# A change to a kernel

A Trainium2 kernel in raw Bass. Each change is traced through the code before it is run; then its result is given, and at the end why.

## The inputs

From the reference program:

~~~python
kernel_name = 'mk_xattn_seq_d2_seqx_r2_f949a3'
~~~

The reference program's inputs, by name, type and shape:

~~~text
x: float32 [8, 100, 640]
ctx_2048: float32 [8, 722, 1024]
fside_S_0: float32 [100]
L0_xattn_Wq: float32 [640, 640]
L0_xattn_Wk: float32 [640, 1024]
L0_xattn_Wv: float32 [640, 1024]
L0_xattn_Wk_ip: float32 [640, 1024]
L0_xattn_Wv_ip: float32 [640, 1024]
L0_xattn_Wo: float32 [640, 640]
L0_xattn_bo: float32 [640]
L1_xattn_Wq: float32 [640, 640]
L1_xattn_Wk: float32 [1024, 640]
L1_xattn_Wv: float32 [1024, 640]
L1_xattn_Wk_ip: float32 [1024, 640]
L1_xattn_Wv_ip: float32 [1024, 640]
L1_xattn_Wout: float32 [640, 640]
L1_xattn_bout: float32 [640]
~~~

## The kernel

This version passes the check below. Parts that the changes do not touch are left out, as marked.

~~~python
from contextlib import ExitStack
import concourse.bass as bass
import numpy as np
from concourse import mybir
ALU = mybir.AluOpType
ACT = mybir.ActivationFunctionType
AX = mybir.AxisListType
F32 = mybir.dt.float32
F32R = mybir.dt.float32r
F16 = mybir.dt.float16
BF16 = mybir.dt.bfloat16
I32 = mybir.dt.int32
P = 128
B, S, C, CC = 8, 100, 640, 1024
TOK = 722
H, D = 20, 32
TEXT = 77
IP = TOK - TEXT
LAYERS = 2
HG = P // D
G = H // HG
KT = CC // P
CT = C // P
NT = 6
ODD = IP - (NT - 1) * P
ODDS = B * ODD
TW = ODDS + B * TEXT
TT = 5
IPO = 96
KW = IPO + IP
SW = KW + 1
N0, N1 = 323, 322
MAXW = IPO + N0
ROWSTEP = 512 - IPO
Q4 = HG * S
QPW = G * Q4 + 32
QHW = G * S + 32
VS = 2 * D + 2
PW = Q4 + 32
MT = B * S // 2
STEPS = B * G
QK = KT // 4
QW = QK * C
CB = 10400
ORDER = (0, 2, 1, 3)
SC = float(D) ** -0.5
SEM = 0.5
TINY = 1e-30
VSC = 2.0 ** -25
TOP = 2.0 ** 14
TOPQ = 2.0 ** 2
SHIFT = 2.0 ** 12
EXP_BITS = 0x7F800000
LOWEST = -3.0e38
POOL_LOW = (1, 3, 5)
def ip_cols(j):
    return (0, P) if j == 0 else (IPO + ODD + (j - 1) * P, IPO + ODD + j * P)
def xattn_pair_kernel(nc, ctx_d, text_d, x_d, w_d, wq_d, wo_d, bias_d, mask_d, const_d, sel_d, kd, qd, vd, cd, out_d):
    with ExitStack() as stack:
        def sb(name, shape, dt):
            return stack.enter_context(nc.sbuf_tensor(name, shape, dt))
        def psum(name, shape, dt=F32):
            return stack.enter_context(nc.psum_tensor(name, shape, dt))
        def sem(name):
            return stack.enter_context(nc.semaphore(name))
        w_hl = sb("w_hl", [P, 2, 2, KT, C], F16)
        cbuf = sb("cbuf", [P, 2, CB], F16)
        raw = sb("raw", [P, KT * TW], F32)
        t_hl = sb("t_hl", [P, 2, KT, TW], F16)
        qo = sb("qo", [P, CT, B * S], F32)
        extra = sb("extra", [P, CT * MT], F32)
        def c_part(b, m):
            return cbuf[:, b, m * KT * IP:(m + 1) * KT * IP].rearrange("p (k t) -> p k t", k=KT)
        ctx_raw = raw[:, 0:KT * IP].rearrange("p (k t) -> p k t", k=KT)
        text_raw = raw[:, :].rearrange("p (k t) -> p k t", k=KT)
        slots = [cbuf[:, 1, 2 * n * QW:2 * (n + 1) * QW].bitcast(F32) for n in range(4)]
        wq = cbuf[:, 0, 0:2 * CT * C].bitcast(F32).rearrange("p (k n) -> p k n", k=CT)
        x_late = cbuf[:, 0, 2 * CT * C:2 * CT * (C + MT)].bitcast(F32).rearrange("p (c t) -> p c t", c=CT)
        x_first = extra[:, :].rearrange("p (c t) -> p c t", c=CT)
        wo = (raw[:, 0:CT * C].rearrange("p (k n) -> p k n", k=CT), wq)
        x_raw = raw[:, CT * C:CT * (C + MT)].rearrange("p (c t) -> p c t", c=CT)
        xq = ((x_first, x_late), (x_first, x_raw))
        sizes = [2 * (NT + 1) * HG * VS // 2, 3 * Q4, 2 * HG * D, IP + 1, C, NT * PW, QHW, HG * KW,
                 QPW, G * TEXT]
        ends = [int(e) for e in np.cumsum([0] + sizes)]
# ... lines 86 to 91 left out
        acc = acc[0:S].rearrange("s (b h d) -> s b h d", b=2, h=HG)
        khl = khl.bitcast(F16)[:, 0:2 * IP].rearrange("p (m t) -> p m t", m=2)
        p_hi, p_lo = (pp[:, m * NT * PW // 2:(m + 1) * NT * PW // 2].bitcast(F16).rearrange("p (t q) -> p t q", t=NT)
                      for m in range(2))
# ... lines 96 to 102 left out
        vt = [arena[:, text_w + 2 * kt_w + n * vt_w:text_w + 2 * kt_w + (n + 1) * vt_w].bitcast(F16)
              .rearrange("p (h v) -> p h v", v=VS) for n in range(2)]
        semq = [raw[0:S, n * IP:(n + 1) * IP] for n in range(2)]
        ti = raw[:, 2 * IP:3 * IP]
        sem_lo = [raw[0:S, 3 * IP + n * SW // 2:3 * IP + (n + 1) * SW // 2].bitcast(BF16) for n in range(2)]
        junk = raw[0:S, 3 * IP + SW:3 * IP + SW + (IP + 1) // 2].bitcast(BF16)[:, 0:IP]
        sem_hi = sb("sem_hi", [S, 2, SW], F32R)
        const = sb("const", [P, P], F32)
        ident = const[:, 0:P]
        ident16 = sb("ident16", [P, P], F16)
        ident_r = sb("ident_r", [S, S], F32R)
        bias = sb("bias", [P, LAYERS, CT], F32)
        mask = sb("mask", [S, LAYERS], F32)
        mx = sb("mx", [S, 2, HG], F32)
        mxh = sb("mxh", [S, P + 4 * HG], F16)
# ... lines 118 to 144 left out
        st = psum("st", [P, 2, 512])
        pv = psum("pv", [P, 2, 512])
        const_in, ready, sel_in = sem("const_in"), sem("ready"), sem("sel_in")
        x_in, wq_in, wo_in = (sem("x_in0"), sem("x_in1")), sem("wq_in"), sem("wo_in")
        text_in, t_parts, t_chain, t_high, t_scaled = (sem("text_in"), sem("t_parts"), sem("t_chain"), sem("t_high"),
                                                       sem("t_scaled"))
        t_low = (sem("t_low_even"), sem("t_low_odd"))
        w_in = [sem(f"w_in{n}") for n in range(4)]
        w_parts, w_chain, w_high, w_low = sem("w_parts"), sem("w_chain"), sem("w_high"), sem("w_low")
        ctx_in, ctx_parts, ctx_chain, ctx_high, ctx_scaled = (sem("ctx_in"), sem("ctx_parts"), sem("ctx_chain"),
                                                              sem("ctx_high"), sem("ctx_scaled"))
        ctx_low = (sem("ctx_low_even"), sem("ctx_low_odd"))
        c_out, c_load = (sem("c_out0"), sem("c_out1")), (sem("c_load0"), sem("c_load1"))
        bank_full, bank_free = (sem("bank_full0"), sem("bank_full1")), (sem("bank_free0"), sem("bank_free1"))
        kt_high, kt_low, kt_out = sem("kt_high"), sem("kt_low"), (sem("kt_out0"), sem("kt_out1"))
        vt_high, vt_low, vt_out = sem("vt_high"), sem("vt_low"), (sem("vt_out0"), sem("vt_out1"))
        tile_pads, odd_unit_ok, odd_at, odd_scaled, odd_placed = (sem("tile_pads"), sem("odd_unit_ok"), sem("odd_at"),
                                                                  sem("odd_scaled"), sem("odd_placed"))
        q_parts, q_chain, q_hi_ok, q_lo_ok, qw_out = (sem("q_parts"), sem("q_chain"), sem("q_hi_ok"), sem("q_lo_ok"),
                                                      sem("qw_out"))
        qp_in, kp_in, vt_in = ((sem(f"{n}0"), sem(f"{n}1")) for n in ("qp_in", "kp_in", "vt_in"))
        kthl_in = sem("kthl_in")
        row_full, row_free = sem("row_full"), sem("row_free")
        k_full, k_high, k_low, kw_out = sem("k_full"), sem("k_high"), sem("k_low"), sem("kw_out")
        v_full, v_high, v_low = sem("v_full"), sem("v_high"), sem("v_low")
        units_ok, scale_steps, row_scale, back_ok, zeroed, pads = (sem("units_ok"), sem("scale_steps"), sem("row_scale"),
                                                                   sem("back_ok"), sem("zeroed"), sem("pads"))
        probs, semq_ok, sem_ok, mxh_ok = sem("probs"), sem("semq_ok"), sem("sem_ok"), sem("mxh_ok")
        s_full, p_high, p_low = sem("s_full"), sem("p_high"), (sem("p_low_dve"), sem("p_low_pool"))
        pv_tile, pv_read, norm, o_sum = sem("pv_tile"), sem("pv_read"), sem("norm"), sem("o_sum")
        y_out = sem("y_out")
        def need(eng, s, n):
            if n > 0:
                eng.wait_ge(s, n)
        def split_done(eng, r):
            for s in ctx_low:
                eng.wait_ge(s, (r + 1) * KT // 2)
        def on_pool(j):
            return j in POOL_LOW
        def low_done(eng, u, j):
            if j < 0:
                u, j = u - 1, j + NT
            if u >= 0:
                mine = [t for t in range(NT) if on_pool(t) == on_pool(j)]
                eng.wait_ge(p_low[on_pool(j)], u * len(mine) + mine.index(j) + 1)
        first_use = []
        for l in range(LAYERS):
            first_use += [("out", l - 1, 0, c) for c in range(CT)] if l else []
            first_use += [("q", l, 0, c) for c in range(CT)]
# ... lines 194 to 197 left out
            first_use += [("vt", l, t, c) for t in range(TT) for c in range(2)] + [("odd", l, 0, c) for c in range(2)]
        first_use += [("out", LAYERS - 1, half, c) for half in range(2) for c in range(CT)]
        USE = {name: n for n, name in enumerate(first_use)}
        def bank_ready(eng, *name):
            n = USE[name]
            need(eng, bank_free[n % 2], n // 2)
            return banks[n % 2], bank_full[n % 2]
        def bank_filled(eng, *name):
            n = USE[name]
            eng.wait_ge(bank_full[n % 2], n // 2 + 1)
            return banks[n % 2], bank_free[n % 2]
        def bank_done(eng, *name):
            n = USE[name]
            eng.wait_ge(bank_free[n % 2], n // 2 + 1)
        row_names = []
        for l in range(LAYERS):
            row_names += [("oT", STEPS - 1)] if l else []
            row_names += [("w", l, 0)] + ([] if l else [("text",)]) + [("w", l, 1), ("w", l, 2)]
# ... lines 216 to 218 left out
            for i in range(B):
                for g in range(G):
# ... lines 221 to 226 left out
                    if u + 1 < (l + 1) * STEPS:
                        row_names += [("max", u + 1, h) for h in range(HG)] + [("shift", u + 1)]
        row_names.append(("oT", LAYERS * STEPS - 1))
        ROW = {name: n for n, name in enumerate(row_names)}
        def row_ready(eng, *name):
            need(eng, row_free, ROW[name])
        def row_filled(eng, *name):
            eng.wait_ge(row_full, ROW[name] + 1)
        def row_done(eng, *name):
            eng.wait_ge(row_free, ROW[name] + 1)
        def placed(n, each):
            return each * (n // 2 + 1)
        def q_rows(r):
            return qo[:, :, r % B * S:(r % B + 1) * S]
        def q_col(g, h):
            return (h * G + g) * S
        def exists(u, l):
            return u < (l + 1) * STEPS
        block = stack.enter_context(nc.Block())
        @block.sync
        def _(sp):
            def place_q(r):
                sp.wait_ge(q_lo_ok, r + 1)
                if r >= 2:
                    sp.wait_ge(qp_in[r % 2], placed(r - 2, 48))
                    sp.wait_ge(s_full, NT * G * (r - 1))
                sp.dma_start(qd[r % 2], qhl[:, :, 0:G * S]).then_inc(qw_out, 16)
# ... lines 254 to 257 left out
            def place_k(n):
                b, g = n // G % B, n % G
                sp.wait_ge(k_low, 2 * n + 2)
                sp.dma_start(kd[b, g, :, :, IPO:KW], khl).then_inc(kw_out, 16)
                sp.wait_ge(kw_out, 16 * (n + 1))
                need(sp, s_full, NT * (n - 1))
                for m, part in enumerate((0, 0, 1)):
                    sp.dma_start(kp[m * D:(m + 1) * D, n % 2],
                                 kd[b, g, :, part].rearrange("(h d) t -> d h t", h=HG)).then_inc(kp_in[n % 2], 16)
            def place_vt(n):
                b, g = n // G % B, n % G
                need(sp, pv_tile, NT * (n - 1))
                sp.dma_start(vst[0:TEXT, n % 2, 0], vd[b * TEXT:(b + 1) * TEXT, g * HG:(g + 1) * HG]
                             ).then_inc(vt_in[n % 2], 16)
            def place_odd(r):
                b = r % B
                need(sp, odd_scaled, r)
                sp.dma_start(odd_in[IPO:IPO + ODD, :], odd_v[b * ODD:(b + 1) * ODD, :]).then_inc(odd_at, 16)
            def place_kt(i):
                if i:
                    row_done(sp, "logit", i - 1)
                for m in range(2):
                    sp.dma_start(kthl[:, m], kd[i, :, :, m, 0:TEXT].rearrange("g p t -> p g t")).then_inc(kthl_in, 16)
            sp.dma_start(const[:], const_d).then_inc(const_in, 16)
            sp.dma_start(bias[:], bias_d).then_inc(const_in, 16)
            sp.dma_start(mask[:], mask_d).then_inc(const_in, 16)
            sp.dma_start(x_first, x_d[0]).then_inc(x_in[0], 16)
            sp.dma_start(wq, wq_d[0]).then_inc(wq_in, 16)
            sp.dma_start(raw[:], text_d).then_inc(text_in, 16)
            sp.dma_start(x_late, x_d[1]).then_inc(x_in[1], 16)
            for s in t_low:
                sp.wait_ge(s, KT // 2)
            sp.dma_start(raw[:, 0:KT * IP], ctx_d[0]).then_inc(ctx_in, 16)
            for l in range(LAYERS):
                for g in range(G):
                    sp.wait_ge(kt_low, 2 * (G * l + g) + 2)
                    for m in range(2):
                        sp.dma_start(kd[:, g, :, m, 0:IPO].rearrange("b p t -> p b t"),
                                     kt[g % 2][:, m]).then_inc(kt_out[g % 2], 16)
                for t in range(TT):
                    n = min(P, B * TEXT - t * P)
                    sp.wait_ge(vt_low, 2 * (TT * l + t) + 2)
# ... lines 300 to 321 left out
                        if i < B - 1:
                            if g == 1 and l:
                                place_kt(i + 1)
                            if g == 2:
                                place_q(r + 1)
                            if g == 3:
                                place_odd(r + 1)
                        if exists(u + 2, l):
                            place_k(u + 2)
            for half in range(2):
                for c in range(CT):
                    bank_done(sp, "out", 1, half, c)
                    sp.dma_start(out_d[half][:, c], xq[1][half][:, c, :]).then_inc(y_out, 16)
            sp.wait_ge(y_out, 16 * 2 * CT)
        @block.tensor
        def _(pe):
            def linear(weight, src, *name):
                _, _, half, c = name
                bank, full = bank_ready(pe, *name)
                for k in range(CT):
                    mm = nc.tensor.matmul(bank[:, 0:MT], weight[:, k, c * P:(c + 1) * P], src[:, k],
                                          start=(k == 0), stop=(k == CT - 1))
                mm.then_inc(full, 1)
            def q_tile(l, half, c):
                if c == 0:
                    pe.wait_ge(wq_in, 16 * (l + 1))
                    if l:
                        for t in range(CT):
                            bank_done(pe, "out", 0, half, t)
                    else:
                        pe.wait_ge(x_in[half], 16)
                linear(wq, xq[l][half], "q", l, half, c)
            def out_tile(l, half, c):
                if c == 0:
                    row_done(pe, "oT", (l + 1) * STEPS - 1 - (0 if half else STEPS // 2))
                    if half == 0:
                        pe.wait_ge(wo_in, 16 * (l + 1))
                        pe.wait_ge(v_low, 2 * (l + 1) * STEPS)
                linear(wo[l], qo[:, :, half * MT:(half + 1) * MT], "out", l, half, c)
            def pairs(out, x, w, ks=range(KT), each_k=None):
                for k in ks:
                    if each_k:
                        each_k(k)
                    for m, (a, b) in enumerate(((0, 0), (0, 1), (1, 0))):
                        mm = nc.tensor.matmul(out, x[a](k), w[b](k), start=(k == 0 and m == 0),
                                              stop=(k == KT - 1 and m == 2))
                return mm
            def text_weights(v, a, b):
                return [lambda k, m=m: tw[:, m, v, k, a:b] for m in range(2)]
            def ip_weights(v, a, b):
                return [lambda k, m=m: w_hl[:, m, v, k, a:b] for m in range(2)]
            def texts(a, b):
                return [lambda k, m=m: t_hl[:, m, k, a:b] for m in range(2)]
            def ips(r, a, b):
                return [lambda k, m=m: c_part(r % 2, m)[:, k, a:b] for m in range(2)]
            def turn(src, chain, n, *name):
                pe.wait_ge(chain, n)
                row_ready(pe, *name)
                nc.tensor.transpose(rows[:, 0, 0:P], src[:, 0:1].to_broadcast([P, P]), ident).then_inc(row_full, 1)
            def weight_turn(l, m):
                turn(ws, w_chain, 5 * (4 * l + m) + 1, "w", l, m)
# ... lines 383 to 393 left out
            def vt_unit(l, t):
                if t == 0:
                    pe.wait_ge(w_low, 16 * l + 8)
                for c in range(2):
                    bank, full = bank_ready(pe, "vt", l, t, c)
                    a = ODDS + t * P
                    b = min(a + P, TW)
                    pairs(bank[0:b - a, 0:C // 2], texts(a, b), text_weights(1, c * C // 2, (c + 1) * C // 2)
                          ).then_inc(full, 1)
            def odd_unit(l):
                pe.wait_ge(w_low, 16 * (l + 1))
                pe.wait_ge(k_low, 2 * l * STEPS + 2)
                for c in range(2):
                    bank, full = bank_ready(pe, "odd", l, 0, c)
                    pairs(bank[:, 0:C // 2], texts(0, P), ip_weights(1, c * C // 2, (c + 1) * C // 2)
                          ).then_inc(full, 1)
            def context_ready(r, k):
                if r < B:
                    pe.wait_ge(ctx_low[k % 2], r * (KT // 2) + k // 2 + 1)
                elif k == 0:
                    pe.wait_ge(c_load[r % 2], placed(r % B, 16))
            def k_part(n, c, half):
                r, g = n // G, n % G
                if half == 0:
                    need(pe, v_low, 2 * (n - 1) + c + 1 if n % STEPS else 0)
                a, w = (0, N0) if c == 0 else (N0, N1)
                ks = range(half * KT // 2, (half + 1) * KT // 2)
                each = (lambda k: context_ready(r, k)) if g == 0 and c == 0 else None
                mm = pairs(banks[c][:, 0:w], ip_weights(0, g * P, (g + 1) * P), ips(r, a, a + w), ks, each)
                if half:
                    mm.then_inc(k_full, 1)
            def v_tile(n, t):
# ... lines 426 to 431 left out
                if t >= 4:
                    mm.then_inc(v_full, 1)
            def max_scores(n, h):
                r, g = n // G, n % G
                if h == 0:
                    pe.wait_ge(kp_in[n % 2], placed(n, 48))
                    if g == 0:
                        pe.wait_ge(qp_in[r % 2], placed(r, 48))
                row_ready(pe, "max", n, h)
                q = qp[0:IPO, r % 2, q_col(g, h):q_col(g, h) + P]
# ... lines 442 to 444 left out
            def max_turn(n):
                pe.wait_ge(mxh_ok, 2 * n + 2)
                row_ready(pe, "shift", n)
                for h in range(HG):
                    mm = nc.tensor.transpose(rows_h[:, h * S:(h + 1) * S], mxh[:, 4 * h:4 * h + P], ident16[0:S, 0:S])
                mm.then_inc(row_full, 1)
# ... lines 451 to 470 left out
            def weigh(u, j):
                low_done(pe, u, j)
                if j == 0:
                    pe.wait_ge(v_low, 2 * u + 2)
                    pe.wait_ge(vt_in[u % 2], placed(u, 16))
                    pe.wait_ge(odd_placed, 2 * u + 2)
                    need(pe, pv_read, u)
# ... lines 478 to 484 left out
            def o_turn(u):
                pe.wait_ge(o_sum, u + 1)
                row_ready(pe, "oT", u)
                nc.tensor.transpose(rows[:, 0, 0:S], acc[:, 0].rearrange("s h d -> s (h d)"),
                                    ident[0:S, 0:S]).then_inc(row_full, 1)
# ... lines 490 to 499 left out
            def turn_probs(i):
                pe.wait_ge(probs, 5 * i + 5)
                row_ready(pe, "pT", i)
                nc.tensor.transpose(rows[:, 0, 0:S], pr[:], ident[0:S, 0:S]).then_inc(row_full, 1)
            def text_ip(i):
# ... lines 505 to 508 left out
                cut = 512 - IPO
                for c, at, (s, e) in ((0, IPO, (0, cut)), (1, 0, (cut, IP))):
                    mm = pairs(rows[0:b - a, c, at:at + e - s], texts(a, b), ips(B + i, s, e))
                mm.then_inc(row_full, 1)
            def semantic(i):
                row_done(pe, "pT", i)
                row_ready(pe, "semq", i)
                cut = 512 - IPO
                for c, at, (s, e) in ((0, IPO, (0, cut)), (1, 0, (cut, IP))):
                    mm = nc.tensor.matmul(rows[0:S, c, at:at + e - s], pT[:], ti[0:TEXT, s:e], start=True, stop=True)
                mm.then_inc(row_full, 1)
            def window(l, i, g):
# ... lines 521 to 531 left out
                if l == 0 and g == 1 and i < B - 1:
                    turn(cs, ctx_chain, 5 * (i + 1) + 1, "ctx", i + 1)
                if more:
                    v_tile(n, 2)
# ... lines 536 to 584 left out
            def first_step(l):
                u = l * STEPS
                for h in range(HG):
                    max_scores(u, h)
                max_turn(u)
# ... lines 590 to 602 left out
            vt_unit(0, 0)
            turn(cs, ctx_chain, 1, "ctx", 0)
            vt_unit(0, 1), vt_unit(0, 2)
            weight_turn(0, 3)
# ... lines 607 to 666 left out
                out_tile(1, 1, c)
        @block.scalar
        def _(act):
            def load_quarter(l, n):
                if l or n >= 4:
                    if n >= 4:
                        act.wait_ge(w_low, 16 * l + n - 3)
                    else:
                        act.wait_ge(v_full, 2 * STEPS)
                        act.wait_ge(c_out[1], 16 * B // 2)
                w, q = ORDER[n // 4], n % 4
                act.dma_start(slots[n % 4], w_d[l * 4 + w][:, q * QW:(q + 1) * QW]).then_inc(w_in[n % 4], 16)
            def split_weight(l, m):
                act.wait_ge(w_chain, 5 * (4 * l + m) + 5)
                for q in range(4):
                    a = q * QK
                    out = tw[:, 0, m] if m < 2 else w_hl[:, 0, m - 2]
                    nc.scalar.activation(out[:, a:a + QK, :].rearrange("p k c -> p (k c)"), slots[q], ACT.Copy,
                                         scale=wscale[:, ORDER[m]:ORDER[m] + 1]).then_inc(w_high, 1)
                    if q and m < 3:
                        load_quarter(l, 4 * m + 3 + q)
                if m < 3:
                    load_quarter(l, 4 * m + 7)
            def split_text(k):
                if k % 2:
                    act.wait_ge(t_scaled, k // 2 + 1)
                nc.scalar.activation(t_hl[:, 0, k, :], text_raw[:, k, :], ACT.Copy,
                                     scale=1.0 if k % 2 else ts[:, 4:5]).then_inc(t_high, 1)
            def split_context(r, k):
                if k % 2:
                    act.wait_ge(ctx_scaled, r * (KT // 2) + (k // 2 + 1))
                nc.scalar.activation(c_part(r % 2, 0)[:, k, :], ctx_raw[:, k, :], ACT.Copy,
                                     scale=1.0 if k % 2 else csb[:, r, 0:1]).then_inc(ctx_high, 1)
            def load_context(r):
                split_done(act, r - 1)
                act.dma_start(raw[:, 0:KT * IP], ctx_d[r]).then_inc(ctx_in, 16)
            def store_context(r):
                split_done(act, r)
                act.dma_start(cd[r], cbuf[:, r % 2, 0:2 * KT * IP]).then_inc(c_out[r % 2], 16)
            def fetch_context(i):
                act.wait_ge(c_out[i % 2], placed(i, 16))
                act.dma_start(cbuf[:, i % 2, 0:2 * KT * IP], cd[i]).then_inc(c_load[i % 2], 16)
            def q_tile(l, half, c):
                bank, free = bank_filled(act, "q", l, half, c)
                nc.scalar.activation(qo[:, c, half * MT:(half + 1) * MT], bank[:, 0:MT], ACT.Copy).then_inc(free, 1)
            def q_split(r):
                act.wait_ge(q_chain, 5 * (r // B) + 5)
                need(act, qw_out, 16 * r)
                if r > B:
                    row_done(act, "logit", r - B - 1)
                nc.scalar.activation(qhl[:, 0, 0:G * S].rearrange("p (g q) -> p g q", g=G), q_rows(r),
                                     ACT.Copy, scale=qs[:, 4:5]).then_inc(q_hi_ok, 1)
# ... lines 719 to 729 left out
            def vt_unit(l, t):
                n = min(P, B * TEXT - t * P)
                for c in range(2):
                    bank, _ = bank_filled(act, "vt", l, t, c)
                    if c == 0 and t >= 2:
                        act.wait_ge(vt_out[t % 2], 16 * (3 if t % 2 == 0 else 2) * l + 16 * (t // 2))
                    nc.scalar.activation(vt[t % 2][0:n, c * H // 2:(c + 1) * H // 2, 0:D],
                                         bank[0:n, 0:C // 2].rearrange("p (h d) -> p h d", d=D), ACT.Copy,
                                         scale=VSC).then_inc(vt_high, 1)
            def odd_unit(l):
                act.wait_ge(odd_unit_ok, l + 1)
                need(act, odd_at, 16 * l * B)
                for c in range(2):
                    bank, free = bank_filled(act, "odd", l, 0, c)
                    nc.scalar.activation(odd_v[:, c * C // 2:(c + 1) * C // 2], bank[0:ODDS, 0:C // 2], ACT.Copy,
                                         scale=oinv[0:ODDS, :]).then_inc(free, 1)
            def k_unit(n, c):
                act.wait_ge(k_full, 2 * n + (c + 1))
                if c == 0:
                    need(act, kw_out, 16 * n)
                a, w = (0, N0) if c == 0 else (N0, N1)
                nc.scalar.activation(khl[:, 0, a:a + w], banks[c][:, 0:w], ACT.Copy, scale=VSC).then_inc(k_high, 1)
            def v_unit(n, c):
                act.wait_ge(v_full, 2 * n + (c + 1))
                if c == 0:
                    need(act, pv_tile, NT * (n - 1))
# ... lines 756 to 761 left out
            def exps(u, j):
                r = u // G
                act.wait_ge(s_full, u * NT + (j + 1))
                low_done(act, u, j - 3)
                need(act, pv_tile, (u - 1) * NT + j + 1)
                if j == 0:
                    act.wait_ge(row_scale, r + 1)
                scale = rs[:, r % 2, 4:5] if j == 0 else rs[:, r % 2, 1:2]
                nc.scalar.activation(p_hi[:, j, 0:Q4], st[:, j % 2, 0:Q4], ACT.Exp, scale=scale)
                nc.scalar.activation(prob[:, j % 3, :], st[:, j % 2, 0:Q4], ACT.Exp, scale=scale).then_inc(p_high, 1)
            def o_turn(u):
                row_filled(act, "oT", u)
                i, g = u // G % B, u % G
                nc.scalar.activation(qo[:, g, i * S:(i + 1) * S], rows[:, 0, 0:S], ACT.Copy).then_inc(row_free, 1)
            def logits(i):
                r = B + i
                row_filled(act, "logit", i)
                act.wait_ge(probs, i * 5 + 2)
                nc.scalar.activation(pr[:, 0:TEXT], rows[0:S, 0, 0:TEXT], ACT.Exp, bias=sm[:, 1:2],
                                     scale=rs[0:S, r % 2, 0:1]).then_inc(row_free, 1)
            def semantic(i):
                act.wait_ge(semq_ok, i + 1)
                if i >= 2:
                    act.wait_ge(s_full, NT * G * (B + i - 1))
                nc.scalar.activation(sem_hi[:, i % 2, IPO:KW], semq[i % 2], ACT.Copy).then_inc(sem_ok, 1)
            def window(l, i, g):
# ... lines 788 to 791 left out
                def split():
                    for k in splits:
                        split_context(r + 1, k)
                        break
                if u % STEPS and more:
                    k_unit(n, 1)
                exps(u, 0)
                if l == 0 and i < B - 1 and g == 1:
                    act.wait_ge(ctx_chain, 5 * (r + 1) + 5)
                    if r >= 1:
                        act.wait_ge(c_out[(r + 1) % 2], placed(r - 1, 16))
                    else:
                        act.wait_ge(w_low, 16)
                split()
                exps(u, 1)
                if l == 0 and g == 3 and i < B - 1:
                    store_context(r + 1)
                    if i < B - 2:
                        load_context(r + 2)
                    else:
                        act.dma_start(wo[0], wo_d[0]).then_inc(wo_in, 16)
                        act.dma_start(x_raw, x_d[1]).then_inc(x_in[1], 16)
                if l == 0 and g == 0 and i == 1:
                    act.dma_start(x_first, x_d[0]).then_inc(x_in[0], 16)
                if l == 0 and g == 0 and i == B - 1:
                    act.wait_ge(c_out[0], 16 * B // 2)
                    act.dma_start(wq, wq_d[1]).then_inc(wq_in, 16)
                if l and g == 4 and i < B - 1:
                    act.wait_ge(v_full, 2 * (u + 1))
                    if i < B - 2:
                        fetch_context(i + 2)
                    else:
                        act.dma_start(wo[1], wo_d[1]).then_inc(wo_in, 16)
                split()
                exps(u, 2)
                if l and i < B - 1 and g == 2:
                    logits(i + 1)
                exps(u, 3)
                if u % STEPS:
                    o_turn(u - 1)
                if more:
                    v_unit(n, 0)
# ... lines 834 to 857 left out
            q_tile(0, 1, 0), q_tile(0, 1, 1)
            q_tile(0, 1, 2), q_tile(0, 1, 3), q_tile(0, 1, 4)
            split_weight(0, 2)
            vt_unit(0, 0)
            act.wait_ge(ctx_chain, 5)
            for k in range(KT):
                split_context(0, k)
            vt_unit(0, 1), vt_unit(0, 2), vt_unit(0, 3)
            split_weight(0, 3)
            store_context(0)
            load_context(1)
            vt_unit(0, 4)
            for c in range(2):
                bank_done(act, "vt", 0, TT - 1, c)
            q_split(0)
            act.wait_ge(kt_out[0], 96)
            act.wait_ge(vt_out[0], 48)
            k_unit(0, 0), k_unit(0, 1)
            odd_unit(0)
            act.wait_ge(pads, 1)
# ... lines 878 to 893 left out
            for c in range(CT):
                q_tile(1, 1, c)
            fetch_context(0)
            split_weight(1, 2)
            kt_unit(1, 0), kt_unit(1, 1), kt_unit(1, 2)
            split_weight(1, 3)
            act.wait_ge(w_low, 32)
            fetch_context(1)
            kt_unit(1, 3), kt_unit(1, 4)
            for t in range(TT):
# ... lines 904 to 921 left out
        def _(pool):
            def clear_tiles(l):
                for n in range(2):
                    nc.gpsimd.memset(kt[n].rearrange("p m b t -> p (m b t)"), 0.0)
                for n in range(2):
                    last = nc.gpsimd.memset(vt[n].rearrange("p h v -> p (h v)"), 1.0)
                last.then_inc(tile_pads, 1)
# ... lines 929 to 943 left out
            def scale_text(k):
                nc.gpsimd.tensor_tensor(text_raw[:, k, :], text_raw[:, k, :], ts[:, 4:5].to_broadcast([P, TW]),
                                        ALU.mult).then_inc(t_scaled, 1)
            def split_text(k):
                pool.wait_ge(t_high, k + 1)
                nc.gpsimd.tensor_tensor(t_hl[:, 1, k, :], text_raw[:, k, :], t_hl[:, 0, k, :],
                                        ALU.subtract).then_inc(t_low[1], 1)
            def scale_context(r, k):
                if k == 1:
                    pool.wait_ge(ctx_chain, r * 5 + 5)
                nc.gpsimd.tensor_tensor(ctx_raw[:, k, :], ctx_raw[:, k, :], csb[:, r, 0:1].to_broadcast([P, IP]),
                                        ALU.mult).then_inc(ctx_scaled, 1)
            def split_context(r, k):
                pool.wait_ge(ctx_high, r * KT + (k + 1))
                nc.gpsimd.tensor_tensor(c_part(r % 2, 1)[:, k, :], ctx_raw[:, k, :], c_part(r % 2, 0)[:, k, :],
                                        ALU.subtract).then_inc(ctx_low[1], 1)
            def scale_odd(r):
                pool.wait_ge(odd_at, 16 * (r + 1))
                pool.wait_ge(row_scale, r + 1)
                nc.gpsimd.tensor_tensor(odd_sc, odd_in[:], rs[:, r % 2, 6:7].to_broadcast([P, C]),
                                        ALU.mult).then_inc(odd_scaled, 1)
# ... lines 965 to 973 left out
            def prob_low(u, j):
                pool.wait_ge(p_high, u * NT + j + 1)
                nc.gpsimd.tensor_tensor(p_lo[:, j, 0:Q4], prob[:, j % 3, :], p_hi[:, j, 0:Q4],
                                        ALU.subtract).then_inc(p_low[1], 1)
# ... lines 978 to 1014 left out
            for k in range(1, KT, 2):
                split_context(0, k)
            for l in range(LAYERS):
                if l:
                    row_filled(pool, "oT", STEPS - 1)
# ... lines 1020 to 1033 left out
        def _(dve):
            def turned_max(ap, *name):
                row_filled(dve, *name)
                nc.vector.tensor_reduce(ap[:, 1:2], rows[:, 0, 0:P], AX.X, ALU.max).then_inc(row_free, 1)
                row_done(dve, *name)
# ... lines 1039 to 1047 left out
            def weight_part(l, n):
                dve.wait_ge(w_in[n % 4], 16 * (4 * l + n // 4 + 1))
                nc.vector.tensor_reduce(wparts[:, n // 4 % 2, n % 4:n % 4 + 1], slots[n % 4], AX.X, ALU.max,
                                        apply_absolute_value=True).then_inc(w_parts, 1)
            def weight_max(l, m):
                dve.wait_ge(w_parts, 16 * l + 4 * m + 4)
                if l or m:
                    dve.wait_ge(w_chain, 5 * (4 * l + m))
                nc.vector.tensor_reduce(ws[:, 0:1], wparts[:, m % 2], AX.X, ALU.max).then_inc(w_chain, 1)
            def weight_scale(l, m):
                w = ORDER[m]
                turned_max(ws, "w", l, m)
                scale_chain(ws, w_chain, 5 * (4 * l + m), wscale[:, w:w + 1], winv[:, w:w + 1])
            def weight_low(l, n):
                m, a = n // 4, n % 4 * QK
                w = ORDER[m]
                dve.wait_ge(w_high, 16 * l + n + 1)
                dst = [tw[:, p, m] if m < 2 else w_hl[:, p, m - 2] for p in range(2)]
                nc.vector.scalar_tensor_tensor(dst[1][:, a:a + QK, :].rearrange("p k c -> p (k c)"), slots[n % 4],
                                               wscale[:, w:w + 1], dst[0][:, a:a + QK, :].rearrange("p k c -> p (k c)"),
                                               ALU.mult, ALU.subtract).then_inc(w_low, 1)
            def weight_parts(l, m, qs):
                for q in qs:
                    weight_part(l, 4 * m + q)
            def weight_lows(l, m, qs):
                for q in qs:
                    weight_low(l, 4 * m + q)
            def text_part(k):
                dve.wait_ge(text_in, 16)
                nc.vector.tensor_reduce(cparts[:, k:k + 1], text_raw[:, k, :], AX.X, ALU.max,
                                        apply_absolute_value=True).then_inc(t_parts, 1)
            def text_low(k):
                dve.wait_ge(t_high, k + 1)
                nc.vector.scalar_tensor_tensor(t_hl[:, 1, k, :], text_raw[:, k, :], ts[:, 4:5], t_hl[:, 0, k, :],
                                               ALU.mult, ALU.subtract).then_inc(t_low[0], 1)
            def context_part(r, k):
                dve.wait_ge(ctx_in, r * 16 + 16)
                nc.vector.tensor_reduce(cparts[:, k:k + 1], ctx_raw[:, k, :], AX.X, ALU.max,
                                        apply_absolute_value=True).then_inc(ctx_parts, 1)
            def context_max(r):
                dve.wait_ge(ctx_parts, r * KT + KT)
                nc.vector.tensor_reduce(cs[:, 0:1], cparts[:], AX.X, ALU.max).then_inc(ctx_chain, 1)
            def context_scale(r):
                turned_max(cs, "ctx", r)
                scale_chain(cs, ctx_chain, 5 * r, csb[:, r, 0:1], csb[:, r, 1:2])
            def context_low(r, k):
                dve.wait_ge(ctx_high, r * KT + (k + 1))
                nc.vector.scalar_tensor_tensor(c_part(r % 2, 1)[:, k, :], ctx_raw[:, k, :], csb[:, r, 0:1],
                                               c_part(r % 2, 0)[:, k, :], ALU.mult, ALU.subtract).then_inc(ctx_low[0], 1)
# ... lines 1097 to 1107 left out
            def vt_unit(l, t):
                n = min(P, B * TEXT - t * P)
                for c in range(2):
                    dve.wait_ge(vt_high, 2 * (TT * l + t) + c + 1)
                    bank, free = bank_filled(dve, "vt", l, t, c)
                    hi, lo = (vt[t % 2][0:n, c * H // 2:(c + 1) * H // 2, m * D:(m + 1) * D] for m in range(2))
                    nc.vector.scalar_tensor_tensor(lo, bank[0:n, 0:C // 2].rearrange("p (h d) -> p h d", d=D), VSC, hi,
                                                   ALU.mult, ALU.subtract).then_inc(free, 1)
                    bank_done(dve, "vt", l, t, c)
                    nc.vector.memset(sm[:, 3:4], 0.0).then_inc(vt_low, 1)
            def out_tile(l, half, c):
                bank, free = bank_filled(dve, "out", l, half, c)
                x = xq[1][half]
                if l == 0:
                    dve.wait_ge(x_in[half], 32)
                nc.vector.scalar_tensor_tensor(x[:, c, :], bank[:, 0:MT], bias[:, l, c:c + 1], x[:, c, :],
                                               ALU.add, ALU.add).then_inc(free, 1)
            def q_part(l, half, c):
                bank_done(dve, "q", l, half, c)
                n = CT * half + c
                nc.vector.tensor_reduce(qparts[:, n:n + 1], qo[:, c, half * MT:(half + 1) * MT], AX.X, ALU.max,
                                        apply_absolute_value=True).then_inc(q_parts, 1)
            def q_max(l):
                dve.wait_ge(q_parts, 2 * CT * (l + 1))
                nc.vector.tensor_reduce(qs[:, 0:1], qparts[:], AX.X, ALU.max).then_inc(q_chain, 1)
            def q_scale(l):
                turned_max(qs, "q", l)
                scale_chain(qs, q_chain, 5 * l, qs[:, 4:5], qs[:, 5:6], TOPQ)
            def q_split(r):
                dve.wait_ge(q_hi_ok, r + 1)
                nc.vector.scalar_tensor_tensor(qhl[:, 1, 0:G * S].rearrange("p (g q) -> p g q", g=G), q_rows(r),
                                               qs[:, 4:5], qhl[:, 0, 0:G * S].rearrange("p (g q) -> p g q", g=G),
                                               ALU.mult, ALU.subtract).then_inc(q_lo_ok, 1)
            def layer_scale(l):
                dve.wait_ge(w_chain, 20 * (l + 1))
                dve.wait_ge(q_chain, 5 * (l + 1))
                nc.vector.tensor_scalar(wrow[:, 0:2], winv[:, 0:2], qs[:, 5:6], SC / VSC, ALU.mult,
                                        ALU.mult).then_inc(units_ok, 1)
                nc.vector.tensor_copy(wrow[:, 2:4], winv[:, 2:4]).then_inc(units_ok, 1)
                nc.vector.tensor_scalar(oinv[:], winv[:, 3:4], ts[:, 5:6], None, ALU.mult).then_inc(odd_unit_ok, 1)
            def new_scale(r):
                l, b, to = r // B, r % B, rs[:, r % 2]
                dve.wait_ge(ctx_chain, 5 * (min(r, B - 1) + 1))
                dve.wait_ge(units_ok, 2 * l + 2)
                if r >= 2:
# ... lines 1153 to 1169 left out
            def k_unit(n, c):
                dve.wait_ge(k_high, 2 * n + (c + 1))
                a, w = (0, N0) if c == 0 else (N0, N1)
                nc.vector.scalar_tensor_tensor(khl[:, 1, a:a + w], banks[c][:, 0:w], VSC, khl[:, 0, a:a + w],
                                               ALU.mult, ALU.subtract).then_inc(k_low, 1)
# ... lines 1175 to 1198 left out
            def shift_parts(n):
                row_done(dve, "max", n, HG - 1)
                nc.vector.tensor_scalar(mx_hi, mx[:], 1.0 / SHIFT, None, ALU.mult).then_inc(mxh_ok, 1)
                dve.wait_ge(mxh_ok, 2 * n + 1)
                nc.vector.scalar_tensor_tensor(mx_lo, mx_hi, -SHIFT, mx[:], ALU.mult, ALU.add).then_inc(mxh_ok, 1)
            def shift_put(n):
                r, g = n // G, n % G
                row_filled(dve, "shift", n)
                out = qp[IPO:P, r % 2, 0:G * Q4].rearrange("p (h q) -> p h q", h=HG)[:, :, g * S:(g + 1) * S]
                nc.vector.tensor_copy(out, rows_h[IPO:P, 0:Q4].rearrange("p (h q) -> p h q", h=HG)).then_inc(row_free, 1)
            def prob_low(u, j):
                dve.wait_ge(p_high, u * NT + (j + 1))
                nc.vector.tensor_tensor(p_lo[:, j, 0:Q4], prob[:, j % 3, :], p_hi[:, j, 0:Q4],
                                        ALU.subtract).then_inc(p_low[0], 1)
# ... lines 1213 to 1232 left out
            def logits(i):
                r, base = B + i, 5 * i
                row_filled(dve, "logit", i)
                dve.wait_ge(row_scale, r + 1)
                nc.vector.tensor_reduce(sm[:, 0:1], rows[0:S, 0, 0:TEXT], AX.X, ALU.max).then_inc(probs, 1)
                dve.wait_ge(probs, base + 1)
                nc.vector.tensor_scalar(sm[:, 1:2], sm[:, 0:1], rs[0:S, r % 2, 0:1], -1.0, ALU.mult,
                                        ALU.mult).then_inc(probs, 1)
            def text_probs(i):
                base = 5 * i
                row_done(dve, "logit", i)
                nc.vector.tensor_reduce(sm[:, 2:3], pr[:, 0:TEXT], AX.X, ALU.add).then_inc(probs, 1)
                dve.wait_ge(probs, base + 3)
                nc.vector.reciprocal(sm[:, 2:3], sm[:, 2:3]).then_inc(probs, 1)
                dve.wait_ge(probs, base + 4)
                nc.vector.tensor_scalar(pr[:, 0:TEXT], pr[:, 0:TEXT], sm[:, 2:3], None, ALU.mult).then_inc(probs, 1)
            def probs_put(i):
                row_filled(dve, "pT", i)
                nc.vector.tensor_copy(pT[:], rows[0:TEXT, 0, 0:S]).then_inc(row_free, 1)
            def text_ip(i):
                row_filled(dve, "ti", i)
                nc.vector.tensor_scalar(ti[0:TEXT, :], rows_f[0:TEXT, IPO:KW], csb[0:TEXT, i, 1:2], ts[0:TEXT, 5:6],
                                        ALU.mult, ALU.mult).then_inc(row_free, 1)
            def semantic(i):
                r = B + i
                row_filled(dve, "semq", i)
                nc.vector.tensor_scalar(semq[i % 2], rows_f[0:S, IPO:KW], rs[0:S, r % 2, 5:6], None,
                                        ALU.mult).then_inc(row_free, 1)
                row_done(dve, "semq", i)
                nc.vector.memset(sm[:, 3:4], 0.0).then_inc(semq_ok, 1)
            def semantic_low(i):
                dve.wait_ge(sem_ok, 2 * i + 1)
                nc.vector.tensor_tensor(sem_lo[i % 2][:, IPO:KW], semq[i % 2], sem_hi[:, i % 2, IPO:KW],
                                        ALU.subtract).then_inc(sem_ok, 1)
# ... lines 1267 to 1277 left out
                def context_work(count):
                    for _, c in zip(range(count), parts):
                        context_part(i + 1 + (g == G - 1), c)
                def low():
                    for c in lows:
                        context_low(i + 1, c)
                        break
# ... lines 1285 to 1342 left out
            def first_step(l):
                for h in range(HG):
                    maxima(l * STEPS, h)
                shift_parts(l * STEPS)
# ... lines 1347 to 1458 left out
def kernel(x, ctx_2048, fside_S_0, L0_xattn_Wq, L0_xattn_Wk, L0_xattn_Wv, L0_xattn_Wk_ip, L0_xattn_Wv_ip,
# ... lines 1460 to 1463 left out
    def rows_first(w):
        w = np.asarray(w)
        return w.reshape(-1, P, w.shape[1]).transpose(1, 0, 2).reshape(P, -1)
# ... lines 1467 to 1476 left out
    arrays = {
        "ctx": ip.reshape(B, P, KT * IP),
        "text": np.concatenate([odd, text], axis=2).reshape(P, KT * TW),
        "x": xs,
        "w": np.stack([rows_first(w) for w in weights]),
        "wq": np.stack([rows_first(np.asarray(L0_xattn_Wq).T), rows_first(L1_xattn_Wq)]).reshape(LAYERS, P, CT, C),
        "wo": np.stack([rows_first(np.asarray(L0_xattn_Wo).T), rows_first(L1_xattn_Wout)]).reshape(LAYERS, P, CT, C),
        "bias": np.stack([np.asarray(b).reshape(CT, P).T for b in (L0_xattn_bo, L1_xattn_bout)], axis=1),
        "mask": np.stack([np.ones(S, np.float32), np.asarray(fside_S_0)], axis=1),
# ... lines 1486 to 1490 left out
    ins = [nc.dram_tensor(n, a.shape, mybir.dt.from_np(a.dtype), kind="ExternalInput").ap() for n, a in arrays.items()]
    kd = nc.dram_tensor("k_dram", (B, G, P, 2, KW), F16, kind="Internal").ap()
    qd = nc.dram_tensor("q_dram", (2, P, 2, G * S), F16, kind="Internal").ap()
    vd = nc.dram_tensor("v_dram", (B * TEXT, H, VS), F16, kind="Internal").ap()
    cd = nc.dram_tensor("c_dram", (B, P, 2 * KT * IP), F16, kind="Internal").ap()
    out = nc.dram_tensor("out_dram", (2, P, CT, MT), F32, kind="ExternalOutput").ap()
    xattn_pair_kernel(nc, *ins, kd, qd, vd, cd, out)
    got = run_bass_kernel_spmd(nc, [arrays], core_ids=[0]).results[0]["out_dram"]
    return got.transpose(0, 3, 2, 1).reshape(B, S, C)
~~~

## The check

Each version is built for the chip and then run in the instruction-level simulator with its race detector on. The run must end, and the outputs must be finite and agree with the reference within bounds. A version can fail by a data race, a semaphore race, a deadlock, NaN or inf, wrong values, a read of memory that it has not written, or a refusal by the build. The simulator fills memory that was never written with NaN and refuses most reads of bytes that still belong to an earlier tile.

## Change 1, to the kernel above

~~~diff
--- before.py
+++ after.py
@@ -41,6 +41,7 @@
 STEPS = B * G
 QK = KT // 4
 QW = QK * C
+CH = KT * IP // 2
 CB = 10400
 ORDER = (0, 2, 1, 3)
 SC = float(D) ** -0.5
@@ -151,7 +152,7 @@
         t_low = (sem("t_low_even"), sem("t_low_odd"))
         w_in = [sem(f"w_in{n}") for n in range(4)]
         w_parts, w_chain, w_high, w_low = sem("w_parts"), sem("w_chain"), sem("w_high"), sem("w_low")
-        ctx_in, ctx_parts, ctx_chain, ctx_high, ctx_scaled = (sem("ctx_in"), sem("ctx_parts"), sem("ctx_chain"),
+        ctx_in, ctx_parts, ctx_chain, ctx_high, ctx_scaled = ((sem("ctx_in0"), sem("ctx_in1")), sem("ctx_parts"), sem("ctx_chain"),
                                                               sem("ctx_high"), sem("ctx_scaled"))
         ctx_low = (sem("ctx_low_even"), sem("ctx_low_odd"))
         c_out, c_load = (sem("c_out0"), sem("c_out1")), (sem("c_load0"), sem("c_load1"))
@@ -278,6 +279,43 @@
                     row_done(sp, "logit", i - 1)
                 for m in range(2):
                     sp.dma_start(kthl[:, m], kd[i, :, :, m, 0:TEXT].rearrange("g p t -> p g t")).then_inc(kthl_in, 16)
+            def load_half(r, h):
+                if r:
+                    split_done(sp, r - 1)
+                sp.dma_start(raw[:, h * CH:(h + 1) * CH], ctx_d[r][:, h * CH:(h + 1) * CH]).then_inc(ctx_in[h], 16)
+            def store_half(r, m):
+                split_done(sp, r)
+                a, b = 2 * m * CH, 2 * (m + 1) * CH
+                sp.dma_start(cd[r][:, a:b], cbuf[:, r % 2, a:b]).then_inc(c_out[r % 2], 16)
+            def fetch_half(i, m):
+                a, b = 2 * m * CH, 2 * (m + 1) * CH
+                sp.wait_ge(c_out[i % 2], placed(i, 32))
+                sp.wait_ge(v_full, 2 * (LAYERS - 1) * STEPS + 2 * G * (i - 1))
+                sp.dma_start(cbuf[:, i % 2, a:b], cd[i][:, a:b]).then_inc(c_load[i % 2], 16)
+            def bulk(l, i, g):
+                if l == 0:
+                    if g < 2:
+                        store_half(i, g)
+                    if g >= 3 and i < B - 2:
+                        load_half(i + 2, g - 3)
+                    if g == 2 and i == 1:
+                        sp.dma_start(x_first, x_d[0]).then_inc(x_in[0], 16)
+                    if g == 3 and i == B - 2:
+                        split_done(sp, B - 1)
+                        sp.dma_start(wo[0], wo_d[0]).then_inc(wo_in, 16)
+                    if g == 4 and i == B - 2:
+                        sp.dma_start(x_raw, x_d[1]).then_inc(x_in[1], 16)
+                    if g == 2 and i == B - 1:
+                        sp.wait_ge(c_out[0], 32 * B // 2)
+                        sp.dma_start(wq, wq_d[1]).then_inc(wq_in, 16)
+                else:
+                    if g == 4 and i < B - 2:
+                        fetch_half(i + 2, 0)
+                    if g == 0 and 0 < i < B - 1:
+                        fetch_half(i + 1, 1)
+                    if g == 4 and i == B - 2:
+                        sp.wait_ge(v_full, 2 * (LAYERS * STEPS - G))
+                        sp.dma_start(wo[1], wo_d[1]).then_inc(wo_in, 16)
             sp.dma_start(const[:], const_d).then_inc(const_in, 16)
             sp.dma_start(bias[:], bias_d).then_inc(const_in, 16)
             sp.dma_start(mask[:], mask_d).then_inc(const_in, 16)
@@ -287,7 +325,8 @@
             sp.dma_start(x_late, x_d[1]).then_inc(x_in[1], 16)
             for s in t_low:
                 sp.wait_ge(s, KT // 2)
-            sp.dma_start(raw[:, 0:KT * IP], ctx_d[0]).then_inc(ctx_in, 16)
+            for h in range(2):
+                load_half(0, h)
             for l in range(LAYERS):
                 for g in range(G):
                     sp.wait_ge(kt_low, 2 * (G * l + g) + 2)
@@ -328,6 +367,7 @@
                                 place_odd(r + 1)
                         if exists(u + 2, l):
                             place_k(u + 2)
+                        bulk(l, i, g)
             for half in range(2):
                 for c in range(CT):
                     bank_done(sp, "out", 1, half, c)
@@ -411,7 +451,7 @@
                 if r < B:
                     pe.wait_ge(ctx_low[k % 2], r * (KT // 2) + k // 2 + 1)
                 elif k == 0:
-                    pe.wait_ge(c_load[r % 2], placed(r % B, 16))
+                    pe.wait_ge(c_load[r % 2], placed(r % B, 32))
             def k_part(n, c, half):
                 r, g = n // G, n % G
                 if half == 0:
@@ -673,7 +713,7 @@
                         act.wait_ge(w_low, 16 * l + n - 3)
                     else:
                         act.wait_ge(v_full, 2 * STEPS)
-                        act.wait_ge(c_out[1], 16 * B // 2)
+                        act.wait_ge(c_out[1], 32 * B // 2)
                 w, q = ORDER[n // 4], n % 4
                 act.dma_start(slots[n % 4], w_d[l * 4 + w][:, q * QW:(q + 1) * QW]).then_inc(w_in[n % 4], 16)
             def split_weight(l, m):
@@ -697,15 +737,9 @@
                     act.wait_ge(ctx_scaled, r * (KT // 2) + (k // 2 + 1))
                 nc.scalar.activation(c_part(r % 2, 0)[:, k, :], ctx_raw[:, k, :], ACT.Copy,
                                      scale=1.0 if k % 2 else csb[:, r, 0:1]).then_inc(ctx_high, 1)
-            def load_context(r):
-                split_done(act, r - 1)
-                act.dma_start(raw[:, 0:KT * IP], ctx_d[r]).then_inc(ctx_in, 16)
-            def store_context(r):
-                split_done(act, r)
-                act.dma_start(cd[r], cbuf[:, r % 2, 0:2 * KT * IP]).then_inc(c_out[r % 2], 16)
             def fetch_context(i):
-                act.wait_ge(c_out[i % 2], placed(i, 16))
-                act.dma_start(cbuf[:, i % 2, 0:2 * KT * IP], cd[i]).then_inc(c_load[i % 2], 16)
+                act.wait_ge(c_out[i % 2], placed(i, 32))
+                act.dma_start(cbuf[:, i % 2, 0:2 * KT * IP], cd[i]).then_inc(c_load[i % 2], 32)
             def q_tile(l, half, c):
                 bank, free = bank_filled(act, "q", l, half, c)
                 nc.scalar.activation(qo[:, c, half * MT:(half + 1) * MT], bank[:, 0:MT], ACT.Copy).then_inc(free, 1)
@@ -799,29 +833,11 @@
                 if l == 0 and i < B - 1 and g == 1:
                     act.wait_ge(ctx_chain, 5 * (r + 1) + 5)
                     if r >= 1:
-                        act.wait_ge(c_out[(r + 1) % 2], placed(r - 1, 16))
+                        act.wait_ge(c_out[(r + 1) % 2], placed(r - 1, 32))
                     else:
                         act.wait_ge(w_low, 16)
                 split()
                 exps(u, 1)
-                if l == 0 and g == 3 and i < B - 1:
-                    store_context(r + 1)
-                    if i < B - 2:
-                        load_context(r + 2)
-                    else:
-                        act.dma_start(wo[0], wo_d[0]).then_inc(wo_in, 16)
-                        act.dma_start(x_raw, x_d[1]).then_inc(x_in[1], 16)
-                if l == 0 and g == 0 and i == 1:
-                    act.dma_start(x_first, x_d[0]).then_inc(x_in[0], 16)
-                if l == 0 and g == 0 and i == B - 1:
-                    act.wait_ge(c_out[0], 16 * B // 2)
-                    act.dma_start(wq, wq_d[1]).then_inc(wq_in, 16)
-                if l and g == 4 and i < B - 1:
-                    act.wait_ge(v_full, 2 * (u + 1))
-                    if i < B - 2:
-                        fetch_context(i + 2)
-                    else:
-                        act.dma_start(wo[1], wo_d[1]).then_inc(wo_in, 16)
                 split()
                 exps(u, 2)
                 if l and i < B - 1 and g == 2:
@@ -864,8 +880,9 @@
                 split_context(0, k)
             vt_unit(0, 1), vt_unit(0, 2), vt_unit(0, 3)
             split_weight(0, 3)
-            store_context(0)
-            load_context(1)
+            for h in range(2):
+                split_done(act, 0)
+                act.dma_start(raw[:, h * CH:(h + 1) * CH], ctx_d[1][:, h * CH:(h + 1) * CH]).then_inc(ctx_in[h], 16)
             vt_unit(0, 4)
             for c in range(2):
                 bank_done(act, "vt", 0, TT - 1, c)
@@ -1081,7 +1098,7 @@
                 nc.vector.scalar_tensor_tensor(t_hl[:, 1, k, :], text_raw[:, k, :], ts[:, 4:5], t_hl[:, 0, k, :],
                                                ALU.mult, ALU.subtract).then_inc(t_low[0], 1)
             def context_part(r, k):
-                dve.wait_ge(ctx_in, r * 16 + 16)
+                dve.wait_ge(ctx_in[k // 4], r * 16 + 16)
                 nc.vector.tensor_reduce(cparts[:, k:k + 1], ctx_raw[:, k, :], AX.X, ALU.max,
                                         apply_absolute_value=True).then_inc(ctx_parts, 1)
             def context_max(r):
~~~

### Trace

1. The diff, in order.
 - `CH = KT * IP // 2` is a new constant, 8·645/2 = 2580.
 - `ctx_in` becomes a pair, `ctx_in0` and `ctx_in1`.
 - On sync, the new `load_half` (raw), `store_half` (cbuf to cd), `fetch_half` (cd to cbuf) and `bulk` also carry the loads of `x_first`, `wo[0]`, `x_raw`, `wq`, `wo[1]`.
 - The first context load becomes two halves. `bulk(l, i, g)` is called at the end of each g trip.
 - PE waits `placed(r % B, 32)` on `c_load`. `load_quarter` waits `32 * B // 2` on `c_out[1]`.
 - On ACT, `load_context` and `store_context` go, and `fetch_context` counts 32.
 - ACT's window waits `placed(r - 1, 32)` and loses all its DMAs. Its preamble loads context 1 in halves and stores nothing.
 - DVE's `context_part` waits `ctx_in[k // 4]`.

2. Extents. `ctx_raw[:, k, :]` is columns 645k to 645k+644. k = 0..3 ends at 2580 = CH, and k = 4..7 ends at 5160, so `k // 4` names exactly the half that holds row k. `store_half(r, m)` covers 0..5160 and 5160..10320 f16 columns, and `c_part` ends at 2·5160 = 10320 < CB = 10400. No out-of-bounds access or gap follows.

3. `ctx_in` counts. Context 0 comes from sync, context 1 from ACT, and contexts 2..7 from `bulk(0, i, 3)` and `bulk(0, i, 4)` for i = 0..5. That is one +16 per half per context, and DVE waits 16(r+1). Can two loads share a count in flight? `load_half(r, h)` waits `split_done(r - 1)`, which needs r·4 on each `ctx_low`. Those splits follow `ctx_chain`, hence all eight `context_part` reads of r-1, hence both loads. The same wait covers the overwrite of raw.

4. `c_out` counts. Stores of context i sit at (0, i, 0) and (0, i, 1), 16 each. Before ACT writes context r+1 over context r-1, it waits `placed(r - 1, 32)`: r = 1 gives 32 on `c_out[0]`, r = 4 gives 64 on `c_out[1]`, r = 6 gives 96 on `c_out[1]`. Could part of a later store fill the count? Store r+1 waits for splits that themselves follow this wait, so it could not. Final totals are 4·32 = 128 per parity, equal to `32 * B // 2`.

5. Waits removed with ACT's store and load. ACT lost `split_done(act, r + 1)`. Was it guarding c_part against late readers in `context_low` or Pool's `split_context`? The `c_out` wait in window g == 1 implies a sync store that itself followed `split_done`. For context 1, r = 0, `w_low` ≥ 16 closes the slots in cbuf 1. PE's readers of the old context are behind ACT's earlier `v_unit` waits on `v_full`, unchanged.

6. Layer 1 fetches. ACT's `fetch_context(0)` and `(1)` add 32 each. The Trainium skill's DMA text says that for a completion increment that is a larger multiple of 16 the sequencer adds the excess. Reaching 32 still needs every engine's increment. Contexts 2..7: half 0 at (1, i, 4), i = 0..5; half 1 at (1, i, 0), i = 1..6 for context i+1. Both sets are 2..7. For context 2, `c_load[0]` becomes 64 = `placed(2, 32)`; for context 7, `c_load[1]` becomes 128.
 The overwrite guard `v_full` is 80 + 10(i-1): context 2 waits 90, all of layer 1's context 0; context 7 waits 140, through context 5. The removed wait 2(u+1) at (1, 0, 4) was 2·45 = 90, the same. `wo[1]` waits 2(80-5) = 150, the removed number at (1, 6, 4).

7. Moved loads. `wo[0]` at (0, 6, 3) waits `split_done(7)`, so raw is free; `x_raw` follows in sync's order. `wq` at (0, 7, 2) waits `c_out[0]` ≥ 128. Are PE's reads of context 6 in cbuf 0 over? u = 37, and sync has just waited `k_low` ≥ 80 in `place_k(39)`. `k_part(39)` waits on `v_low` of unit 38, after context 6 whose last unit is 34. `x_first` at (0, 1, 2) comes after `q_lo_ok` waits, which follow all first-layer q tiles. Each is ordered.

8. Does sync's place in the window starve DVE? `bulk` follows `place_k(u + 2)`, which waits `k_low` ≥ 2(u+2)+2. In ACT's window, `v_unit(n, 0)` needs `pv_tile` ≥ 6(n-1) and stands before the last exps of u. With n = u+2 it would need all six tiles of u and hang the passing code, so n = u+1. Then `k_unit(n, 1)` at the start of window u+1 is what releases `place_k(u + 2)`.
 So half 0 of context i+2, at (0, i, 3), is issued as window (i, 4) begins, and half 1 as window (i+1, 0) begins. DVE's `context_work` reads parts of i+2 in window (i, 4) and the rest in (i+1, 0). If only k 0..3 are read at g = 4, after the k unit, all proceeds. A k ≥ 4 read at g = 4 would wait on `ctx_in[1]`, while sync waits for a `k_low` that DVE makes later: a hang.

9. The contents of `parts` and the counts passed to `context_work` are in left-out lines of DVE's window. The printed form `i + 1 + (g == G - 1)` shows two windows sharing eight parts; the new split at 4 fits an even share but does not prove it. This stays open.

10. Other sync cycles. ACT at (i, 1) waits for store i-1, issued no later than sync's (i-1, 1), released by window (i-1, 2). `load_half` at (0, i, 3) waits splits of i+1; `place_k` of unit (i+1, 0) has already required them, since `k_part` with g == 0 waits each row through `context_ready`. `fetch_half(i + 1, 1)` at (1, i, 0) is issued near window (i, 1), ahead of that context's first `k_part` near (i, 3). PE waits for both halves at k == 0. No cycle appears here.

11. `text_ip` also reads cbuf in layer 1, and its opening lines are left out. Any count it holds on `c_load` cannot be checked. The printed `context_ready` wait for the new total covers it wherever a g == 0 `k_part` precedes it.

12. Weighing. Counts, extents and overwrites all close. The riskiest new access is the late load of half 1 into raw: its bytes are closed by `split_done(sp, r - 1)` and `dve.wait_ge(ctx_in[k // 4], ...)`, its liveness rests on the unseen share of parts. If that share puts a k ≥ 4 read at g == 4, a deadlock in layer 0 would come first. The even halves and the matched waits favour a pass.

Verdict before the run: it passes the check (chance of passing: 68 in 100).

### Result

The version passed the check. It also gave the right result on a Trainium2 chip.

## Why change 1 passed

A near version failed with a semaphore race:

~~~text
SemaphoreRace: DVE (I-32468) waits for semaphore $122 ctx_in >= 48, which can be met by Activation (I-27208) (incremented it to 48) and also by Activation (I-27211) (incremented it to 64): on hardware the wait may pass after either.
~~~

From that version to this one:

~~~diff
--- before.py
+++ after.py
@@ -153,5 +153,5 @@
         w_in = [sem(f"w_in{n}") for n in range(4)]
         w_parts, w_chain, w_high, w_low = sem("w_parts"), sem("w_chain"), sem("w_high"), sem("w_low")
-        ctx_in, ctx_parts, ctx_chain, ctx_high, ctx_scaled = (sem("ctx_in"), sem("ctx_parts"), sem("ctx_chain"),
+        ctx_in, ctx_parts, ctx_chain, ctx_high, ctx_scaled = ((sem("ctx_in0"), sem("ctx_in1")), sem("ctx_parts"), sem("ctx_chain"),
                                                               sem("ctx_high"), sem("ctx_scaled"))
         ctx_low = (sem("ctx_low_even"), sem("ctx_low_odd"))
@@ -283,5 +283,5 @@
                 if r:
                     split_done(sp, r - 1)
-                sp.dma_start(raw[:, h * CH:(h + 1) * CH], ctx_d[r][:, h * CH:(h + 1) * CH]).then_inc(ctx_in, 16)
+                sp.dma_start(raw[:, h * CH:(h + 1) * CH], ctx_d[r][:, h * CH:(h + 1) * CH]).then_inc(ctx_in[h], 16)
             def store_half(r, m):
                 split_done(sp, r)
@@ -883,5 +883,5 @@
             for h in range(2):
                 split_done(act, 0)
-                act.dma_start(raw[:, h * CH:(h + 1) * CH], ctx_d[1][:, h * CH:(h + 1) * CH]).then_inc(ctx_in, 16)
+                act.dma_start(raw[:, h * CH:(h + 1) * CH], ctx_d[1][:, h * CH:(h + 1) * CH]).then_inc(ctx_in[h], 16)
             vt_unit(0, 4)
             for c in range(2):
@@ -1099,5 +1099,5 @@
                                                ALU.mult, ALU.subtract).then_inc(t_low[0], 1)
             def context_part(r, k):
-                dve.wait_ge(ctx_in, r * 32 + (k // 4 + 1) * 16)
+                dve.wait_ge(ctx_in[k // 4], r * 16 + 16)
                 nc.vector.tensor_reduce(cparts[:, k:k + 1], ctx_raw[:, k, :], AX.X, ALU.max,
                                         apply_absolute_value=True).then_inc(ctx_parts, 1)
~~~

The place most easily broken is the load of a context as two DMAs into `raw`. `context_part` reads row k as soon as its own half has landed, while the other half may still be in flight.

In the near version both halves raised one `ctx_in`, and DVE waited `r * 32 + (k // 4 + 1) * 16`. For r = 1 and k below 4 that is 48. The message names the two increments that can meet it: Activation I-27208 (to 48) and I-27211 (to 64), the two halves issued back to back after `split_done(act, 0)`. Only issue order stood between them, and the Trainium skill's DMA text says two DMAs in flight on one semaphore can fill each other's count. DVE could then reduce stale rows. A chip run of the near version: not run.

Here each half raises `ctx_in[h]` and DVE waits `dve.wait_ge(ctx_in[k // 4], r * 16 + 16)`. Since `CH` is 2580 = 4·645, rows 0..3 lie exactly in half 0. Per half there is one +16 per context, and the next load of that half follows `split_done` of the previous context, so no two increments of one semaphore are in flight together.

`c_out` still takes two halves per context, and so does `c_load` for contexts 2 to 7 (`fetch_context` raises it by 32 with one DMA for contexts 0 and 1), but every wait is for the full 32 per context. The rule comes from the message and the skill.

The trace in hindsight. The forecast was right. Steps 2 and 3 decided it: 4·645 = 2580 = `CH` ties `k // 4` to the half, and one +16 per half per context is ordered by `split_done`. Steps 4 and 6 close the shared `c_out` and `c_load` by full counts (128 per parity, 64 and 128 for contexts 2 and 7). Steps 9 and 11 rested on left-out lines, the contents of `parts` and the opening of `text_ip`; step 8 inferred n = u+1 from `pv_tile`. The pass settles that the late half 1 load does not deadlock and that no hidden count in `text_ip` broke.

To carry over. When one DMA is split into pieces whose consumer waits for them separately, check that pieces in flight together, each awaited separately, have their own semaphores. A shared semaphore is sound only where every increment that a wait did not count is ordered after that wait or after the increments that the wait counted.
